# A change to a kernel

A Trainium2 kernel in Tile for eight cores. Each change is traced through the code before it is run; then its result is given, and at the end why.

## The reference

~~~python
import numpy as np
import jax
import jax.numpy as jnp
def _softmax(x, axis=-1):
    return jax.nn.softmax(x, axis=axis)
def _gelu(x):
    return jax.nn.gelu(x, approximate=True)
def _silu(x):
    return jax.nn.silu(x)
def _sigmoid(x):
    return jax.nn.sigmoid(x)
def _layernorm(x, axis=-1, eps=1e-05):
    m = jnp.mean(x, axis=axis, keepdims=True)
    v = jnp.var(x, axis=axis, keepdims=True)
    return (x - m) / jnp.sqrt(v + eps)
def _scatter_add(tgt, idx, src, axis=0):
    return tgt.at[idx].add(src)
def _segment_sum(src, seg, n):
    return jax.ops.segment_sum(src, seg, n)
kernel_name = 'mk_flamingo_gated_d1_seqx_r4_717db2'
def setup_float32(seed: int=0):
    np.random.seed(seed)
    _w = jnp.asarray
    def _rec_inputs():
        import jax
        import jax.numpy as jnp
        _rk = jax.random.key(0)
        x = -0.0002928 + 1 * jax.random.normal(jax.random.fold_in(_rk, 1), (4, 1024, 256), jnp.float32)
        _lenS = 1024 - jax.random.randint(jax.random.fold_in(_rk, 7), (4,), 0, max(1, 1024 // 4) + 1, jnp.int32)
        _lenS2 = 64 - jax.random.randint(jax.random.fold_in(_rk, 8), (4,), 0, max(1, 64 // 4) + 1, jnp.int32)
        _ctx_1024P = jax.random.normal(jax.random.fold_in(_rk, 11), (4, 16, 256), jnp.float32)
        _ctx_1024c = jax.random.dirichlet(jax.random.fold_in(_rk, 511), 0.3 * jnp.ones((16,), jnp.float32), (4, 64))
        _ctx_1024t = jnp.einsum('bsk,bkd->bsd', _ctx_1024c, _ctx_1024P)
        _ctx_1024t = _ctx_1024t * jax.lax.rsqrt(jnp.mean(jnp.square(_ctx_1024t)) + 1e-12) * 0.953939
        ctx_1024 = -1.39393e-06 + 0.999914 * (_ctx_1024t + 0.3 * jax.random.normal(jax.random.fold_in(_rk, 611), (4, 64, 256), jnp.float32))
        _g = jax.random.normal(jax.random.fold_in(_rk, 9001), (2, 1), jnp.float32)
        _g = jnp.sign(_g) * jnp.maximum(jnp.abs(_g), 1.0) + (_g == 0) * 1.0
        g_xattn = _g[0]
        g_ffn = _g[1]
        return (x, ctx_1024, g_xattn, g_ffn)
    x, ctx_1024, g_xattn, g_ffn = _rec_inputs()
    def _L0_xattn_setup():
        import jax, jax.numpy as jnp
        import numpy as np
        B, L, D_MODEL = (2, 512, 256)
        N_HEADS, D_K = (16, 64)
        key = jax.random.key(0)
        ks = jax.random.split(key, 8)
        std = float(np.sqrt(2.0 / (D_MODEL + D_K)))
        std_p = float(np.sqrt(1.0 / (N_HEADS * D_K)))
        return {'q': jax.random.normal(ks[0], (B, L, D_MODEL), jnp.float32), 'k': jax.random.normal(ks[1], (B, L, D_MODEL), jnp.float32), 'v': jax.random.normal(ks[2], (B, L, D_MODEL), jnp.float32), 'w_qs': jax.random.normal(ks[3], (N_HEADS, D_MODEL, D_K), jnp.float32) * std, 'w_ks': jax.random.normal(ks[4], (N_HEADS, D_MODEL, D_K), jnp.float32) * std, 'w_vs': jax.random.normal(ks[5], (N_HEADS, D_MODEL, D_K), jnp.float32) * std, 'w_proj': jax.random.normal(ks[6], (D_MODEL, N_HEADS * D_K), jnp.float32) * std_p, 'b_proj': jnp.zeros((D_MODEL,), jnp.float32)}
    _L0_xattn_all = _L0_xattn_setup()
    _L0_xattn_in = {k: v for k, v in _L0_xattn_all.items() if k in ('w_qs', 'w_ks', 'w_vs', 'w_proj', 'b_proj')}
    del _L0_xattn_all
    def _L0_ffn_setup():
        import jax, jax.numpy as jnp
        import numpy as np
        K = 2
        key = jax.random.key(0)
        k1, k2, k3, k4 = jax.random.split(key, 4)
        B, S, D, E, F = (2, 256, 256, 8, 1024)
        x = jax.random.normal(k1, (B, S, D), dtype=jnp.float32)
        gate_w = jax.random.normal(k2, (E, D), dtype=jnp.float32) * (1.0 / np.sqrt(D))
        w1 = jax.random.normal(k3, (E, D, F), dtype=jnp.float32) * (1.0 / np.sqrt(D))
        w2 = jax.random.normal(k4, (E, F, D), dtype=jnp.float32) * (1.0 / np.sqrt(F))
        return {'x': x, 'gate_w': gate_w, 'w1': w1, 'w2': w2}
    _L0_ffn_all = _L0_ffn_setup()
    _L0_ffn_in = {k: v for k, v in _L0_ffn_all.items() if k in ('gate_w', 'w1', 'w2')}
    del _L0_ffn_all
    return {'x': x, 'ctx_1024': ctx_1024, 'g_xattn': g_xattn, 'g_ffn': g_ffn, 'L0_xattn_w_qs': _L0_xattn_in['w_qs'], 'L0_xattn_w_ks': _L0_xattn_in['w_ks'], 'L0_xattn_w_vs': _L0_xattn_in['w_vs'], 'L0_xattn_w_proj': _L0_xattn_in['w_proj'], 'L0_xattn_b_proj': _L0_xattn_in['b_proj'], 'L0_ffn_gate_w': _L0_ffn_in['gate_w'], 'L0_ffn_w1': _L0_ffn_in['w1'], 'L0_ffn_w2': _L0_ffn_in['w2']}
def reference_float32(x, ctx_1024, g_xattn, g_ffn, L0_xattn_w_qs, L0_xattn_w_ks, L0_xattn_w_vs, L0_xattn_w_proj, L0_xattn_b_proj, L0_ffn_gate_w, L0_ffn_w1, L0_ffn_w2):
    import jax
    import jax.numpy as jnp
    def _L0_xattn_ref(q, k, v, w_qs, w_ks, w_vs, w_proj, b_proj):
        import jax, jax.numpy as jnp
        import numpy as np
        B, L, D_MODEL = (2, 512, 256)
        N_HEADS, D_K = (16, 64)
        qh = jnp.einsum('bld,hdk->hblk', q, w_qs)
        kh = jnp.einsum('bld,hdk->hblk', k, w_ks)
        vh = jnp.einsum('bld,hdk->hblk', v, w_vs)
        attn = jax.nn.softmax(jnp.einsum('hblk,hbmk->hblm', qh, kh), axis=-1)
        out = jnp.einsum('hblm,hbmk->hblk', attn, vh) * qh
        out = out.transpose(1, 2, 0, 3).reshape(q.shape[0], q.shape[1], -1)
        return out @ w_proj.T + b_proj
    def _L0_ffn_ref(x, gate_w, w1, w2):
        import jax, jax.numpy as jnp
        import numpy as np
        K = 2
        D = x.shape[-1]
        xt = x.reshape(-1, D)
        T = xt.shape[0]
        E = gate_w.shape[0]
        logits = jnp.einsum('td,ed->te', xt, gate_w)
        w_topk, sel = jax.lax.top_k(logits, K)
        w_topk = jax.nn.softmax(w_topk.astype(jnp.float32), axis=-1).astype(x.dtype)
        combine = jnp.zeros((T, E), dtype=x.dtype)
        combine = combine.at[jnp.arange(T)[:, None], sel].add(w_topk)
        h = jax.nn.silu(jnp.einsum('td,edf->tef', xt, w1))
        y = jnp.einsum('tef,efd->ted', h, w2)
        out = jnp.einsum('ted,te->td', y, combine)
        return out.reshape(x.shape)
    x = x + jnp.tanh(g_xattn[0]) * _L0_xattn_ref(_layernorm(x, axis=-1), ctx_1024, ctx_1024, L0_xattn_w_qs, L0_xattn_w_ks, L0_xattn_w_vs, L0_xattn_w_proj, L0_xattn_b_proj)
    x = x + jnp.tanh(g_ffn[0]) * _L0_ffn_ref(_layernorm(x, axis=-1), L0_ffn_gate_w, L0_ffn_w1, L0_ffn_w2)
    return x
_drawn_inputs = setup_float32
def setup_float32(seed=0):
    import zlib
    import numpy as np
    out = dict(_drawn_inputs(seed))
    spreads = {'L0_xattn_b_proj': (0.0, 0.1)}
    factors = {}
    for name, (base, spread) in spreads.items():
        noise = np.random.default_rng([zlib.crc32(name.encode()), seed]).standard_normal(out[name].shape)
        drawn = base * np.exp(spread * noise) if base else spread * noise
        out[name] = jnp.asarray(drawn.astype(out[name].dtype))
    for name, factor in factors.items():
        out[name] = (out[name] * factor).astype(out[name].dtype)
    return out
def setup_inputs():
    return {k: jnp.asarray(v).astype(jnp.bfloat16) for k, v in setup_float32(0).items()}
def reference(**inputs):
    out = reference_float32(**{k: v.astype(jnp.float32) for k, v in inputs.items()})
    return jax.tree.map(lambda v: v.astype(jnp.bfloat16), out)
~~~

## The kernel

This version passes the check below. Parts that the changes do not touch are left out, as marked.

~~~python
from concourse import bass, mybir
from concourse.libnrt import ArmIdentity
from concourse.replica_groups import get_dma_mask_from_physical
F32 = mybir.dt.float32
F16 = mybir.dt.float16
BF16 = mybir.dt.bfloat16
ACT = mybir.ActivationFunctionType
ALU = mybir.AluOpType
AX = mybir.AxisListType
PS = bass.MemoryType.PSUM
I32 = mybir.dt.int32
U32 = mybir.dt.uint32
NT = 4
CAP = 96
def input_shard_spec():
    return {
        "x": (("core_a", "core_b"), "hbm", None),
        "ctx_1024": (("core_a", "core_b"), None, None),
    }
def kernel(tc, ins, outs):
    nc = tc.nc
    x, ctx = ins["x"], ins["ctx_1024"]
# ... lines 23 to 26 left out
    with (
        tc.tile_pool(name="const", bufs=1) as cp,
        tc.tile_pool(name="act", bufs=1) as ap,
        tc.tile_pool(name="work", bufs=2) as wp_,
        tc.tile_pool(name="moe", bufs=2) as mo,
        tc.tile_pool(name="psum", bufs=1, space=PS, reuse_waits="tile") as ps,
    ):
        at_scope = tc.tile_pool(name="attn", bufs=1)
        at = at_scope.__enter__()
        def bank(shape, dtype, name, tag):
            return ps.tile(shape, dtype, name=name, tag=tag, bufs={"a": 2, "b": 2, "c": 1, "v": 2, "r": 1}[tag])
        def after(inst, earlier):
            tc.add_manual_dep(inst.ins, earlier.ins.name, mybir.DependencyInfo(mybir.DependencyClass.NoSync, mybir.DependencyReason.DATA),
                              reason="issue order")
        nc.scalar.preload_act_table_set("natural_log_exp_and_others")
        xs = cp.tile([128, NT, 256], BF16, name="xs")
# ... lines 43 to 45 left out
        cs = at.tile([64, 256], BF16, name="cs")
        nc.scalar.dma_start(out=cs[:], in_=ctx[:, :, :].rearrange("b m d -> (b m) d"))
        gx = cp.tile([128, 2], BF16, name="gx")
        nc.gpsimd.dma_start(out=gx[:, 0:1], in_=ins["g_xattn"][:].rearrange("(o d) -> o d", o=1).broadcast_to([128, 1]))
        nc.gpsimd.dma_start(out=gx[:, 1:2], in_=ins["g_ffn"][:].rearrange("(o d) -> o d", o=1).broadcast_to([128, 1]))
        wq_s = at.tile([128, 2, 1024], BF16, name="wq_s")
        wk_s = at.tile([128, 2, 1024], BF16, name="wk_s")
# ... lines 53 to 57 left out
        wv_s = at.tile([128, 2, 16, 64], BF16, name="wv_s")
        for c in range(2):
            nc.sync.dma_start(out=wv_s[:, c], in_=wv[:, c * 128:(c + 1) * 128, :].rearrange("h p k -> p h k"))
        wpT = at.tile([128, 8, 256], BF16, name="wpT")
        nc.sync.dma_start(out=wpT[:], in_=wp[:, :], transpose=True)
        w1_s = cp.tile([128, 8, 2, 1024], BF16, name="w1_s")
        w2_s = cp.tile([128, 8, 8, 256], BF16, name="w2_s")
# ... lines 65 to 67 left out
        warm = cp.tile([128, 512], BF16, name="warm")
        nc.vector.memset(warm[:], 0.0)
        idf = cp.tile([128, 128], F16, name="idf")
# ... lines 71 to 73 left out
        idb = cp.tile([128, 128], BF16, name="idb")
        nc.gpsimd.tensor_copy(idb[:], idf[:])
        epst = cp.tile([128, 1], F32, name="epst")
        nc.vector.memset(epst[:], 1e-5)
        kbd = at.tile([128, 8, 128], F16, name="kbd")
        nc.vector.memset(kbd[:], 0.0)
        vbd = at.tile([128, 8, 128], F16, name="vbd")
        nc.vector.memset(vbd[:], 0.0)
        mx = at.tile([128, NT, 128], BF16, name="mx")
        nc.vector.memset(mx[:], 0.0)
        bp_s = at.tile([128, 256], BF16, name="bp_s")
        nc.gpsimd.dma_start(out=bp_s[:], in_=bp[:].rearrange("(o d) -> o d", o=1).broadcast_to([128, 256]))
        gw_s = cp.tile([8, 256], BF16, name="gw_s")
        nc.gpsimd.dma_start(out=gw_s[:], in_=gw[:, :])
        nind = at.tile([128, 8, 2, 64], BF16, name="nind")
# ... lines 89 to 91 left out
        ones_bd = cp.tile([128, 128], F16, name="ones_bd")
# ... lines 93 to 95 left out
        ones_f = cp.tile([128, 128], F16, name="ones_f")
        nc.gpsimd.memset(ones_f[:], 1.0)
        ust = cp.tile([128, 128], F16, name="ust")
        nc.gpsimd.affine_select(out=ust[:], in_=ones_f[:], compare_op=ALU.is_gt, fill=0.0,
                                base=0, pattern=[[1, 128]], channel_multiplier=-1)
        io_i = cp.tile([128, CAP], I32, name="io_i")
        nc.gpsimd.iota(io_i[:], pattern=[[1, CAP]], base=1, channel_multiplier=0)
        io1 = cp.tile([128, CAP], F16, name="io1")
        nc.gpsimd.tensor_copy(io1[:], io_i[:])
        ip_i = cp.tile([128, 1], I32, name="ip_i")
        nc.gpsimd.iota(ip_i[:], pattern=[[0, 1]], base=1, channel_multiplier=1)
        sid = cp.tile([128, 1], F32, name="sid")
        nc.gpsimd.tensor_copy(sid[:], ip_i[:])
        ie_i = cp.tile([128, 2, 2, 8], I32, name="ie_i")
        nc.gpsimd.iota(ie_i[:], pattern=[[0, 2], [0, 2], [1, 8]], base=0, channel_multiplier=0)
        ioe = cp.tile([128, 2, 2, 8], F32, name="ioe")
        nc.gpsimd.tensor_copy(ioe[:], ie_i[:])
        eo_i = cp.tile([128, 2, 8], I32, name="eo_i")
        nc.gpsimd.iota(eo_i[:], pattern=[[0, 2], [CAP, 8]], base=-1, channel_multiplier=0)
        eoff = cp.tile([128, 2, 8], F32, name="eoff")
        nc.gpsimd.tensor_copy(eoff[:], eo_i[:])
        mhalf = cp.tile([128, 2], F32, name="mhalf")
        nc.gpsimd.memset(mhalf[:], -0.5)
        mone = cp.tile([128, 2], F32, name="mone")
        nc.gpsimd.memset(mone[:], -1.0)
        euler = cp.tile([128, 2], F32, name="euler")
        nc.gpsimd.memset(euler[:], 2.718281828459045)
        xn = at.tile([128, NT, 256], F16, name="xn")
        st1 = ap.tile([128, NT, 6], F32, name="st1")
        mv1 = ap.tile([128, NT, 2], F32, name="mv1")
        rs1 = ap.tile([128, NT], F32, name="rs1")
        def act_rstd(mv, rs, g):
            sl = slice(2 * g, 2 * g + 2)
            lv = wp_.tile([128, 2], F32, name="lv")
            nc.scalar.activation(lv[:], mv[:, sl, 1], ACT.Ln, bias=epst[:])
            nc.scalar.activation(rs[:, sl], lv[:], ACT.Exp, scale=-0.5)
# ... lines 132 to 139 left out
        tga = cp.tile([128, 2], F32, name="tga")
# ... lines 141 to 144 left out
        tg = cp.tile([128, 2], F32, name="tg")
        nc.vector.tensor_scalar(tg[:], tga[:], -2.0, 1.0, op0=ALU.mult, op1=ALU.add)
        bg = at.tile([128, 256], F32, name="bg")
        nc.gpsimd.tensor_scalar(bg[:], bp_s[:], tg[:, 0:1], None, op0=ALU.mult)
        xsb = at.tile([128, NT, 256], F32, name="xsb")
        for t in range(NT):
            nc.gpsimd.tensor_tensor(xsb[:, t, :], xs[:, t, :], bg[:], op=ALU.add)
        xnT = at.tile([128, 2, 512], F16, name="xnT")
        ctT = at.tile([128, 2, 128], BF16, name="ctT")
        gT = cp.tile([128, 2, 8], F16, name="gT")
        qT = at.tile([128, 8, 512], F16, name="qT")
        mxT = at.tile([128, 512], BF16, name="mxT")
        ao = at.tile([128, 8, 512], F16, name="ao")
        x1 = ap.tile([128, NT, 256], F16, name="x1")
        xn2 = ap.tile([128, NT, 256], F16, name="xn2")
        st2 = ap.tile([128, NT, 6], F32, name="st2")
        mv2 = ap.tile([128, NT, 2], F32, name="mv2")
        rs2 = ap.tile([128, NT], F32, name="rs2")
        lg = ap.tile([128, NT, 8], F32, name="lg")
        v8 = ap.tile([128, NT, 8], F32, name="v8")
        ix8 = ap.tile([128, NT, 8], U32, name="ix8")
        mk = ap.tile([128, NT, 2, 8], F32, name="mk")
        mskp = ap.tile([128, 2, 3, 8], F16, name="mskp")
        nc.gpsimd.memset(mskp[:], 0.0)
        cw = ap.tile([128, NT, 8], F32, name="cw")
        sidx = ap.tile([128, 2, 2], I32, name="sidx")
        swt = ap.tile([128, 2, 2], F32, name="swt")
        cnt = ap.tile([128, 2, 8], F32, name="cnt")
        rk = ap.tile([128, NT, 8], F32, name="rk")
        def transpose_xn(g):
            px = bank([128, 2, 256], F16, "px", "rv"[g])
            for c in range(2):
                for t in range(2):
                    nc.tensor.transpose(px[:, c, t * 128:(t + 1) * 128], xn[:, 2 * g + t, c * 128:(c + 1) * 128], idf[:])
            (nc.scalar.copy if g else nc.vector.tensor_copy)(xnT[:, :, g * 256:(g + 1) * 256], px[:])
        def keys(hf):
            pk = bank([128, 4, 64], F32, "pk", "c")
            for j in range(4):
                for c in range(2):
                    nc.tensor.matmul(pk[:, j, :], wk_s[:, c, (hf * 4 + j) * 128:(hf * 4 + j + 1) * 128], ctT[:, c, 0:64],
                                     start=(c == 0), stop=(c == 1))
            copy = nc.scalar.copy if hf else nc.vector.tensor_copy
            copy(kbd[0:64, hf * 4:hf * 4 + 4, 0:64], pk[0:64])
            copy(kbd[64:128, hf * 4:hf * 4 + 4, 64:128], pk[64:128])
        def queries(g, j0, eng=None, tag="v"):
            if True:
                pq = bank([128, 2, 256], F32, "pq", tag)
                for j in range(2):
                    for c in range(2):
                        nc.tensor.matmul(pq[:, j, :], wq_s[:, c, (j0 + j) * 128:(j0 + j + 1) * 128],
                                         xnT[:, c, g * 256:(g + 1) * 256], start=(c == 0), stop=(c == 1))
                (eng.tensor_copy if eng else nc.scalar.copy)(qT[:, j0:j0 + 2, g * 256:(g + 1) * 256], pq[:])
        s1s, pms = {}, {}
        def s1_pe(hf, t, tag="a"):
            s1 = s1s[hf, t] = bank([128, 4, 128], F32, "s1", tag)
            for j in range(4):
                nc.tensor.matmul(s1[:, j, :], qT[:, hf * 4 + j, t * 128:(t + 1) * 128], kbd[:, hf * 4 + j, :],
                                 start=True, stop=True)
        def max_dve(hf, t):
            nc.vector.tensor_reduce(mx[:, t, hf * 8:hf * 8 + 8], s1s[hf, t][:].rearrange("p j (h m) -> p (j h) m", h=2),
                                    axis=AX.X, op=ALU.max)
        def mx_pe(g):
            pm = pms[g] = bank([128, 2, 128], BF16, "pm", "a")
            for t in range(2):
                nc.tensor.transpose(pm[:, t, :], mx[:, 2 * g + t, :], idb[:])
        def mx_dve(g):
            nc.vector.tensor_copy(mxT[:, g * 256:(g + 1) * 256], pms[g][:].rearrange("p t m -> p (t m)"))
        exps, avs, lns, rcs, qss = {}, {}, {}, {}, {}
        def s2_pe(g, j0):
            tk = slice(g * 256, (g + 1) * 256)
            s2 = exps[g, j0] = bank([128, 2, 256], F32, "s2", "b")
            for j in range(2):
                nc.tensor.matmul(s2[:, j, :], kbd[:, j0 + j, :], qT[:, j0 + j, tk], start=(j == 0), stop=False,
                                 skip_group_check=True)
        def s2_max_pe(g, j0):
            for j in range(2):
                nc.tensor.matmul(exps[g, j0][:, j, :], nind[:, j0 + j].rearrange("p a m -> p (a m)"),
                                 mxT[:, g * 256:(g + 1) * 256], start=False, stop=True, skip_group_check=True)
        def exp_act(g, j0):
            pT = wp_.tile([128, 2, 256], F16, name="pT", bufs=5)
            nc.scalar.activation(pT[:], exps[g, j0][:], ACT.Exp)
            exps[g, j0] = pT
        def sm_pe(g, j0, tag="c"):
            pT = exps[g, j0]
            sm = lns[g, j0] = bank([128, 2, 256], F32, "sm", tag)
            nc.tensor.matmul(sm[:].rearrange("p j m -> p (j m)"), ones_bd[:], pT[:].rearrange("p j m -> p (j m)"),
                             start=True, stop=True)
        def av_pe(g, j0):
            pT = exps[g, j0]
            av = avs[g, j0] = bank([128, 2, 256], F32, "av", "a" if j0 == 6 or (g, j0) == (0, 4) else "v")
            for j in range(2):
                nc.tensor.matmul(av[:, j, :], vbd[:, j0 + j, :], pT[:, j, :], start=True, stop=True)
        def ln_act(g, j0):
            ls = wp_.tile([128, 2, 256], F32, name="ls", bufs=3)
            nc.scalar.activation(ls[:], lns[g, j0][:], ACT.Ln)
            lns[g, j0] = ls
        def rc_act(g, j0):
            rc = rcs[g, j0] = wp_.tile([128, 2, 256], F16, name="rc", bufs=4)
            nc.scalar.activation(rc[:], lns[g, j0][:], ACT.Exp, scale=-1.0)
        def qs_mul(g, j0, eng):
            qs = qss[g, j0] = wp_.tile([128, 2, 256], F16, name="qs", bufs=4)
            eng.tensor_tensor(qs[:], rcs[g, j0][:], qT[:, j0:j0 + 2, g * 256:(g + 1) * 256], op=ALU.mult)
        def ao_dve(g, j0, *js):
            tk = slice(g * 256, (g + 1) * 256)
            if not js:
                nc.vector.tensor_tensor(ao[:, j0:j0 + 2, tk], avs[g, j0][:], qss[g, j0][:], op=ALU.mult)
            for j in js:
                nc.vector.tensor_tensor(ao[:, j0 + j, tk], avs[g, j0][:, j, :], qss[g, j0][:, j, :], op=ALU.mult)
        pvs = {}
        def values_pe(n, tag="v"):
            pv = pvs[n] = bank([128, 4, 2, 64], F32, "pv", tag)
            for c in range(2):
                nc.tensor.matmul(pv[:].rearrange("p a b k -> p (a b) k"), ctT[:, c, :],
                                 wv_s[:, c, n * 8:n * 8 + 8, :], start=(c == 0), stop=(c == 1))
        def values_dve(n):
            nc.vector.tensor_copy(vbd[0:64, n * 4:n * 4 + 4, 0:64], pvs[n][0:64, :, 0, :])
            nc.vector.tensor_copy(vbd[64:128, n * 4:n * 4 + 4, 64:128], pvs[n][64:128, :, 1, :])
        def values(n, tag="v"):
            values_pe(n, tag)
            values_dve(n)
        def router_weights():
            gst = cp.tile([8, 6], F32, name="gst")
            gmv = cp.tile([8, 2], F32, name="gmv")
            gc = cp.tile([8, 256], F16, name="gc")
            nc.vector.bn_stats(gst[:], gw_s[:])
            nc.vector.bn_aggr(gmv[:], gst[:])
            nc.vector.tensor_scalar(gc[:], gw_s[:], gmv[:, 0:1], None, op0=ALU.subtract)
            pg = bank([128, 2, 8], F16, "pg", "b")
            for c in range(2):
                nc.tensor.transpose(pg[:, c, :], gc[:, c * 128:(c + 1) * 128], idf[0:8, 0:8])
            nc.vector.tensor_copy(gT[:], pg[:])
        rt = {}
        def pp_pe(g, *js):
            if js[0] == 0:
                rt["pp", g] = bank([128, 2, 256], F32, "pp", "rc"[g])
            for j in js:
                for t in range(2):
                    nc.tensor.matmul(rt["pp", g][:, t, :], ao[:, j, (2 * g + t) * 128:(2 * g + t + 1) * 128], wpT[:, j, :],
                                     start=(j == 0 and t == 0), stop=(j == 7), skip_group_check=True)
        def x1_dve(g):
            for t in range(2):
                nc.vector.scalar_tensor_tensor(x1[:, 2 * g + t, :], rt["pp", g][:, t, :], tg[:, 0:1], xsb[:, 2 * g + t, :],
                                               op0=ALU.mult, op1=ALU.add)
        def stats_dve(t):
            nc.vector.bn_stats(st2[:, t, :], x1[:, t, :])
        def rstd_dve(g):
            sl = slice(2 * g, 2 * g + 2)
            for t in (2 * g, 2 * g + 1):
                nc.vector.bn_aggr(mv2[:, t, :], st2[:, t, :])
            if g:
                ve = wp_.tile([128, 2], F32, name="ve")
                nc.gpsimd.tensor_scalar(ve[:], mv2[:, sl, 1], 1e-5, None, op0=ALU.add)
                nc.gpsimd.tensor_tensor(rs2[:, sl], ve[:], mhalf[:], op=ALU.pow)
            else:
                act_rstd(mv2, rs2, g)
        def xn2_dve(g):
            for t in (2 * g, 2 * g + 1):
                nc.vector.tensor_scalar(xn2[:, t, :], x1[:, t, :], mv2[:, t, 0:1], rs2[:, t:t + 1],
                                        op0=ALU.subtract, op1=ALU.mult)
        def px2_pe(g):
            px2 = rt["px2", g] = bank([128, 2, 2, 128], F16, "px2", "r")
            for t in range(2):
                for c in range(2):
                    nc.tensor.transpose(px2[:, t, c, :], x1[:, 2 * g + t, c * 128:(c + 1) * 128], idf[:])
        def xT2_dve(g):
            xT2 = rt["xT2", g] = wp_.tile([128, 2, 2, 128], F16, name="xT2")
            nc.vector.tensor_copy(xT2[:], rt["px2", g][:])
        def pl_pe(g):
            pl = rt["pl", g] = bank([128, 2, 8], F32, "pl", "r")
            for t in range(2):
                for c in range(2):
                    nc.tensor.matmul(pl[:, t, :], rt["xT2", g][:, t, c, :], gT[:, c, :], start=(c == 0), stop=(c == 1))
        def mask_dve(g):
            pl = rt["pl", g]
            msk = mskp[:, g, 1:3, :]
            for t in range(2):
                nc.vector.max(v8[:, 2 * g + t, :], pl[:, t, :])
            nc.vector.tensor_tensor(msk[:], pl[:], v8[:, 2 * g:2 * g + 2, 1:2].broadcast_to([128, 2, 8]), op=ALU.is_ge)
            if g:
                nc.vector.tensor_copy(lg[:, 2:4, :], pl[:])
        def pr_pe(g):
            pr = rt["pr", g] = bank([128, 2, 8], F32, "pr", "ar"[g])
            nc.tensor.matmul(pr[:], ust[:], mskp[:, g, 1:3, :], start=True, stop=False)
            nc.tensor.matmul(pr[:], ones_f[:], mskp[:, g, 0:2, :], start=False, stop=True)
        def rk_dve(g):
            nc.vector.scalar_tensor_tensor(rk[:, 2 * g:2 * g + 2, :], rt["pr", g][:], 1.0, mskp[:, g, 1:3, :],
                                           op0=ALU.add, op1=ALU.mult)
        def longest_list(g):
            pn = bank([128, 8], F32, "pn", "rc"[g])
            for t in range(2):
                nc.tensor.matmul(pn[:], ones_f[:], mskp[:, g, 1 + t, :], start=(t == 0), stop=(t == 1))
            nc.vector.tensor_copy(cnt[:, g], pn[:])
        scr = [nc.dram_tensor(f"rw_scr{g}", [32, 128], F16) for g in range(2)]
        rwB = [None, None]
        def keep_warm(n):
            pz = bank([128, 512], F32, "pz", "b")
            for i in range(n):
                nc.tensor.matmul(pz[:], warm[:, 0:128], warm[:], start=True, stop=True)
        def choices_dve(g):
            sl = slice(2 * g, 2 * g + 2)
            for t in (2 * g, 2 * g + 1):
                nc.vector.max_index(ix8[:, t, :], v8[:, t, :], lg[:, t, :] if g else rt["pl", 0][:, t, :])
            ixf = wp_.tile([128, 2, 2], F32, name="ixf")
            nc.vector.tensor_copy(ixf[:], ix8[:, sl, 0:2])
            nc.vector.tensor_tensor(mk[:, sl], ioe[:], ixf[:].unsqueeze(3).broadcast_to([128, 2, 2, 8]), op=ALU.is_equal)
        tb = {}
        def weights_pool(g):
            sl = slice(2 * g, 2 * g + 2)
            dm = wp_.tile([128, 2], F32, name="dm")
            nc.gpsimd.tensor_tensor(dm[:], v8[:, sl, 1], v8[:, sl, 0], op=ALU.subtract)
            nc.gpsimd.tensor_tensor(dm[:], dm[:], rs2[:, sl], op=ALU.mult)
            ed = wp_.tile([128, 2], F32, name="ed")
            nc.gpsimd.tensor_tensor(ed[:], euler[:], dm[:], op=ALU.pow)
            wt = tb["wt", g] = wp_.tile([128, 2, 2], F32, name="wt")
            nc.gpsimd.tensor_scalar(wt[:, 0], ed[:], 1.0, None, op0=ALU.add)
            nc.gpsimd.tensor_tensor(wt[:, 0], wt[:, 0], mone[:], op=ALU.pow)
            nc.gpsimd.tensor_scalar(wt[:, 0], wt[:, 0], tg[:, 1:2], None, op0=ALU.mult)
            nc.gpsimd.tensor_tensor(wt[:, 1], wt[:, 0], ed[:], op=ALU.mult)
        def table_pool(g):
            sl = slice(2 * g, 2 * g + 2)
            wt = tb["wt", g]
            rw = tb["rw", g] = wp_.tile([128, 2, 2, 8], F16, name="rw")
            nc.gpsimd.tensor_copy(rw[:, 0], rk[:, sl, :])
            wa = wp_.tile([128, 2, 8], F32, name="wa")
            wb = wp_.tile([128, 2, 8], F32, name="wb")
            nc.gpsimd.tensor_tensor(wa[:], mk[:, sl, 0, :], wt[:, 0].unsqueeze(2).broadcast_to([128, 2, 8]), op=ALU.mult)
            nc.gpsimd.tensor_tensor(wb[:], mk[:, sl, 1, :], wt[:, 1].unsqueeze(2).broadcast_to([128, 2, 8]), op=ALU.mult)
            nc.gpsimd.tensor_tensor(cw[:, sl, :], wa[:], wb[:], op=ALU.add)
            nc.gpsimd.tensor_copy(rw[:, 1], cw[:, sl, :])
        def table_pe(g):
            pt = tb["pt", g] = bank([32, 128], F16, "pt", "r")
            nc.tensor.transpose(pt[:], tb["rw", g][:].rearrange("p a t e -> p (a t e)"), idf[:])
        def table_dve(g):
            rwT = wp_.tile([32, 128], F16, name="rwT")
            nc.vector.tensor_copy(rwT[:], tb["pt", g][:])
            nc.sync.dma_start(out=scr[g][:, :], in_=rwT[:])
            rwB[g] = mo.tile([128, 8, 2, 2, 128], F16, name="rwB")
            sv = scr[g][:, :].rearrange("(a t e) p -> e a t p", a=2, e=8)
            for e in range(8):
                for a in range(2):
                    nc.sync.dma_start(out=rwB[g][:, e, a], in_=sv[e, a].unsqueeze(0).broadcast_to([128, 2, 128]))
        y_scr = nc.dram_tensor("y_scr", [8 * CAP, 256], F16)
        def slots_pool():
            mk0, rk0 = mk[:, 0:2], rk[:, 0:2, :]
            sel = wp_.tile([128, 2, 2, 2, 8], F32, name="sel")
            sl = wp_.tile([128, 2, 2, 8], F32, name="sl")
            nc.gpsimd.tensor_scalar(sl[:, 0], rk0, float(CAP), None, op0=ALU.min)
            nc.gpsimd.tensor_tensor(sl[:, 0], sl[:, 0], eoff[:], op=ALU.add)
            nc.gpsimd.tensor_scalar(sl[:, 1], rk0, float(CAP), None, op0=ALU.is_le)
            for a in range(2):
                nc.gpsimd.tensor_tensor(sel[:, a], mk0, sl[:, a].unsqueeze(2).broadcast_to([128, 2, 2, 8]), op=ALU.mult)
            tb["sel"] = sel
        def slots_dve():
            sr = tb["sr"] = wp_.tile([128, 2, 2, 2], F32, name="sr")
            nc.vector.tensor_reduce(sr[:].rearrange("p a t k -> p (a t k)"), tb["sel"][:].rearrange("p a t k e -> p (a t k) e"),
                                    axis=AX.X, op=ALU.add)
        def slots_end_pool():
            nc.gpsimd.tensor_copy(sidx[:], tb["sr"][:, 0])
            nc.gpsimd.tensor_tensor(swt[:], tb["sr"][:, 1], tb["wt", 0][:].rearrange("p k t -> p t k"), op=ALU.mult)
        ys, yTs, Ws = {}, {}, [[], []]
        xgs, hs = {}, {}
        Ps = {}
        def P_dve(g, e):
            P = Ps[g, e] = mo.tile([128, 2, CAP], F16, name="P", bufs=6)
            for t in range(2):
                nc.vector.tensor_scalar(P[:, t, :], io1[:], rk[:, 2 * g + t, e:e + 1], None, op0=ALU.is_equal)
        def xg_pe(g, e):
            xgp = xgs[g, e] = bank([128, 2, CAP], F32, "xgp", {(0, 0): "b", (0, 2): "r"}.get((g, e), "a"))
            for c in range(2):
                for t in range(2):
                    nc.tensor.matmul(xgp[:, c, :], xn2[:, 2 * g + t, c * 128:(c + 1) * 128], Ps[g, e][:, t, :],
                                     start=(t == 0), stop=(t == 1))
        def xg_dve(g, e):
            xg = mo.tile([128, 2, CAP], F16, name="xg", bufs=3)
            nc.vector.tensor_copy(xg[:], xgs[g, e][:])
            xgs[g, e] = xg
        def dispatch(g, e):
            P_dve(g, e)
            xg_pe(g, e)
            xg_dve(g, e)
        def hidden(g, e, tags="ab"):
            xg = xgs[g, e]
            h = hs[g, e] = mo.tile([128, 8, CAP], F16, name="h", bufs=3)
            for jj in range(2):
                ph = bank([128, 4, CAP], F32, "ph", tags[jj])
                for k in range(4):
                    j = jj * 4 + k
                    for c in range(2):
                        nc.tensor.matmul(ph[:, k, :], w1_s[:, e, c, j * 128:(j + 1) * 128], xg[:, c, :],
                                         start=(c == 0), stop=(c == 1))
                nc.scalar.activation(h[:, jj * 4:jj * 4 + 4, :], ph[:], ACT.Silu)
        def project(g, e):
            pyT = bank([128, 2, CAP], F32, "pyT", "v")
            for c in range(2):
                for j in range(8):
                    nc.tensor.matmul(pyT[:, c, :], w2_s[:, e, j, c * 128:(c + 1) * 128], hs[g, e][:, j, :],
                                     start=(j == 0), stop=(j == 7))
            yT = yTs[g, e] = mo.tile([128, 2, CAP], F16, name="yT", bufs=3)
            nc.scalar.copy(yT[:], pyT[:])
        def rows(g, e):
            py = bank([128, 256], F16, "py", "v")
            for c in range(2):
                nc.tensor.transpose(py[0:CAP, c * 128:(c + 1) * 128], yTs[g, e][:, c, :], idf[:])
            keep_rows(g, e, py)
        def project_rows(g, e):
            py = bank([128, 256], F32, "py", "v")
            for j in range(8):
                rt["py"] = nc.tensor.matmul(py[0:CAP], hs[g, e][:, j, :], w2_s[:, e, j, :], start=(j == 0), stop=(j == 7))
            keep_rows(g, e, py)
        def keep_rows(g, e, py):
            y = ys[g, e] = mo.tile([128, 256], F16, name=f"y{e}")
            nc.vector.tensor_copy(y[0:CAP], py[0:CAP])
            if g == 0:
                nc.sync.dma_start(out=y_scr[e * CAP:(e + 1) * CAP, :], in_=y[0:CAP])
        def weigh(g, e):
            W = mo.tile([128, 256], F16, name=f"W{e}")
            rb = rwB[g][0:CAP, e].rearrange("s a t p -> s a (t p)")
            nc.vector.scalar_tensor_tensor(W[0:CAP], rb[:, 0], sid[0:CAP], rb[:, 1], op0=ALU.is_equal, op1=ALU.mult)
            Ws[g].append(W)
        for i in range(10):
            pz = bank([128, 512], F32, "pz", "a")
            nc.tensor.matmul(pz[:], warm[:, 0:128], warm[:], start=True, stop=True)
        transpose_xn(0)
        pc = bank([128, 2, 64], BF16, "pc", "c")
        for c in range(2):
            nc.tensor.transpose(pc[:, c, :], cs[:, c * 128:(c + 1) * 128], idb[0:64, 0:64])
        nc.vector.tensor_copy(ctT[:, :, 0:64], pc[:])
        nc.vector.tensor_copy(ctT[:, :, 64:128], pc[:])
# ... lines 473 to 475 left out
        with tc.manual_schedule(engines=by_hand):
            pool, dve, act = nc.gpsimd, nc.vector, nc.scalar
            queries(0, 0)
            queries(0, 2)
# ... lines 480 to 488 left out
            queries(1, 2)
            s1_pe(1, 0, "b")
            s1_pe(1, 1, "b")
            max_dve(1, 0)
            max_dve(1, 1)
            queries(1, 4)
            queries(1, 6)
# ... lines 496 to 502 left out
            exp_act(0, 2)
            s1_pe(0, 2)
            max_dve(0, 2)
            sm_pe(0, 0)
            ln_act(0, 0)
            s2_pe(0, 4)
            s2_max_pe(0, 4)
            exp_act(0, 4)
            rc_act(0, 0)
            qs_mul(0, 0, pool)
            s1_pe(0, 3)
            max_dve(0, 3)
            sm_pe(0, 2, "r")
            ln_act(0, 2)
            s2_pe(0, 6)
            s2_max_pe(0, 6)
            exp_act(0, 6)
            rc_act(0, 2)
            qs_mul(0, 2, pool)
            s1_pe(1, 2)
            max_dve(1, 2)
            s1_pe(1, 3)
            max_dve(1, 3)
            sm_pe(0, 4)
            ln_act(0, 4)
            rc_act(0, 4)
            qs_mul(0, 4, pool)
            values(0)
            values_pe(1, "a")
            mx_pe(1)
            mx_dve(1)
            values_dve(1)
            sm_pe(0, 6, "r")
            ln_act(0, 6)
            rc_act(0, 6)
            s2_pe(1, 0)
            av_pe(0, 0)
            ao_dve(0, 0)
            s2_max_pe(1, 0)
            exp_act(1, 0)
            av_pe(0, 2)
            ao_dve(0, 2)
            s2_pe(1, 2)
            s2_max_pe(1, 2)
            exp_act(1, 2)
            qs_mul(0, 6, dve)
            av_pe(0, 4)
            ao_dve(0, 4)
            av_pe(0, 6)
            ao_dve(0, 6)
            pp_pe(0, 0)
            sm_pe(1, 0)
            ln_act(1, 0)
            rc_act(1, 0)
            qs_mul(1, 0, dve)
            pp_pe(0, 1)
            pp_pe(0, 2, 3)
            sm_pe(1, 2, "a")
            ln_act(1, 2)
            rc_act(1, 2)
            qs_mul(1, 2, pool)
            av_pe(1, 0)
            pp_pe(0, 4, 5)
            ao_dve(1, 0)
            pp_pe(0, 6, 7)
            x1_dve(0)
            s2_pe(1, 4)
# ... lines 570 to 614 left out
        ot = ap.tile([128, NT, 256], BF16, name="ot")
        at_scope.__exit__(None, None, None)
        with tc.tile_pool(name="tail", bufs=1, reuse_waits="tile") as tp:
            every = tp.tile([128, NT, 8, 256], BF16, name="every")
            flag = ap.tile([128, 1], I32, name="flag")
# ... lines 620 to 691 left out
            with tc.collective(replica_groups=[list(range(8))], shared_outs=[every[:]], sems=NT) as cc:
                yts = {}
                def fetch(t):
                    for k in range(2):
                        yt = yts[t, k] = tp.tile([128, 256], F16, name=f"yt{t}{k}")
                        nc.gpsimd.indirect_dma_start(out=yt[:], out_offset=None, in_=y_scr[:, :],
                                                     in_offset=bass.IndirectOffsetOnAxis(ap=sidx[:, t, k:k + 1], axis=0))
                def fetched(t):
                    ya = tp.tile([128, 256], F32, name=f"ya{t}")
                    nc.vector.scalar_tensor_tensor(ya[:], yts[t, 0][:], swt[:, t, 0:1], x1[:, t, :], op0=ALU.mult, op1=ALU.add)
                    nc.vector.scalar_tensor_tensor(ot[:, t, :], yts[t, 1][:], swt[:, t, 1:2], ya[:], op0=ALU.mult, op1=ALU.add)
                    nc.sync.dma_start(out=of[:, t, 0, :], in_=ot[:, t, :])
                def combine(t):
                    g = t // 2
                    acc = bank([128, 256], F32, "acc", "cr"[t % 2])
                    for e in range(8):
                        mm = nc.tensor.matmul(acc[:], Ws[g][e][0:CAP, (t % 2) * 128:(t % 2 + 1) * 128], ys[g, e][0:CAP],
                                         start=(e == 0), stop=(e == 7))
                        if e == 0:
                            after(mm, rt["py"])
                    summed = nc.vector.tensor_tensor(ot[:, t, :], acc[:], x1[:, t, :], op=ALU.add)
                    nc.scalar.dma_start(out=of[:, t, 0, :], in_=ot[:, t, :])
                    return summed
                def send(g):
                    for arm in tc.SwitchCoreId([mybir.EngineType.Pool], n=128):
                        rank = arm.logical % 8
                        root = arm.logical - rank
                        if rank == 0 and g == 0:
                            cc.wait_entry_barrier(synchronizes=[every[:]])
                        for t in (2 * g, 2 * g + 1):
                            if rank:
                                cc.remote_dma(every[:, t, rank, :], ot[:, t, :], remote_sem=cc.sems[t], pid=phys[root].pnc,
                                              routing_id=phys[root].rid,
                                              dma_engine_mask=get_dma_mask_from_physical(arm.pa.phys, phys[root].phys))
                            else:
                                n = sum(get_dma_mask_from_physical(phys[root + r].phys, arm.pa.phys).bit_count()
                                        for r in range(1, 8))
                                cc.wait_inc(cc.sems[t], n, acquire=[every[:, t]])
                def store(t):
                    return nc.sync.dma_start(out=of[:, t, 1:, :], in_=every[:, t, 1:, :])
                engines = mybir.ALL_ENGINES
                _, (longest,) = nc.values_load_multi_w_load_instructions(flag[0:1, 0:1], engines, min_val=0, max_val=256)
                with tc.If(longest > CAP):
                    wt0 = tb["wt", 0]
                    wab = tp.tile([128, 2, 2, 8], F32, name="wab")
# ... lines 737 to 740 left out
                    wov = tp.tile([128, NT, 8], F32, name="wov")
                    nc.vector.scalar_tensor_tensor(wov[:], rk[:], float(CAP), cw[:], op0=ALU.is_gt, op1=ALU.mult)
                    xo = tp.tile([128, 2, 512], F16, name="xo")
# ... lines 744 to 749 left out
                    le = tp.tile([128, 8], F32, name="le")
                    nc.vector.tensor_tensor(le[:], cnt[:, 0], cnt[:, 1], op=ALU.max)
                    over = tp.tile([128, 8], F32, name="over")
                    nc.vector.tensor_scalar(over[:], le[:], float(CAP), None, op0=ALU.is_gt)
                    n_f = tp.tile([128, 1], F32, name="n_f")
                    nc.vector.tensor_reduce(n_f[:], over[:], axis=AX.X, op=ALU.add)
                    lu = tp.tile([128, 8], F32, name="lu")
                    nc.vector.scalar_tensor_tensor(lu[:], le[:], 8.0, ioe[:, 0, 0, :], op0=ALU.mult, op1=ALU.add)
                    lv8 = tp.tile([128, 8], F32, name="lv8")
                    nc.vector.max(lv8[:], lu[:])
                    lix = tp.tile([128, 8], U32, name="lix")
                    nc.vector.max_index(lix[:], lv8[:], lu[:])
                    oi = tp.tile([128, 9], I32, name="oi")
# ... lines 763 to 765 left out
                    with tc.For_i(0, n_over) as i:
                        _, (e,) = nc.values_load_multi_w_load_instructions(oi[0:1, bass.ds(i, 1)], engines, min_val=0, max_val=7)
                        w1e, w2e = w1_s[:, bass.ds(e, 1)], w2_s[:, bass.ds(e, 1)]
                        ho = tp.tile([128, 8, 512], F16, name="ho")
# ... lines 770 to 782 left out
                with tc.manual_schedule(engines=by_hand - {mybir.EngineType.Pool}):
                    P_dve(1, 2)
                    for e in range(1, 8):
# ... lines 786 to 799 left out
                        if e == 3:
                            weigh(1, 0)
                        if e in (4, 5):
                            fetched(e - 4)
                        if e == 6:
                            weigh(1, 2)
                            weigh(1, 3)
                            weigh(1, 4)
                        if e == 7:
                            weigh(1, 6)
                        project(1, e - 1)
                        if e == 1:
                            P_dve(1, 5)
                        if e == 4:
                            weigh(1, 1)
                        if e == 5:
                            send(0)
                        if e == 6:
                            weigh(1, 5)
                        if e == 7:
                            weigh(1, 7)
                    project_rows(1, 7)
                    rows(1, 6)
# ... lines 823 to 827 left out
                tc.add_manual_dep(store(2).ins, last.ins.name, mybir.DependencyInfo(mybir.DependencyClass.Sync, mybir.DependencyReason.DATA),
# ... lines 829 to 831 left out
~~~

## The check

Each version is built for the chip and then run in the instruction-level simulator with its race detector on. The run must end, and the outputs must be finite and agree with the reference within bounds. A version can fail by a data race, a semaphore race, a deadlock, NaN or inf, wrong values, a read of memory that it has not written, or a refusal by the build. The simulator fills memory that was never written with NaN and refuses most reads of bytes that still belong to an earlier tile. Tile gives a tile its slot at its first write; tiles of one tag take their slots in the order in which the code first writes them, while other ready work may be reordered; a deadlock over slots is found when the kernel is built.

## Change 1, to the kernel above

~~~diff
--- before.py
+++ after.py
@@ -12,6 +12,7 @@
 U32 = mybir.dt.uint32
 NT = 4
 CAP = 96
+CHUNKS = -(-4 * CAP // 128)
 def input_shard_spec():
     return {
         "x": (("core_a", "core_b"), "hbm", None),
@@ -106,6 +107,11 @@
         nc.gpsimd.iota(ip_i[:], pattern=[[0, 1]], base=1, channel_multiplier=1)
         sid = cp.tile([128, 1], F32, name="sid")
         nc.gpsimd.tensor_copy(sid[:], ip_i[:])
+        iq_i = cp.tile([128, CHUNKS], I32, name="iq_i")
+        nc.gpsimd.iota(iq_i[:], pattern=[[128, CHUNKS]], base=0, channel_multiplier=1)
+        iq = cp.tile([128, CHUNKS], F32, name="iq")
+        nc.gpsimd.tensor_copy(iq[:], iq_i[:])
+        sidq = cp.tile([128, CHUNKS], F32, name="sidq")
         ie_i = cp.tile([128, 2, 2, 8], I32, name="ie_i")
         nc.gpsimd.iota(ie_i[:], pattern=[[0, 2], [0, 2], [1, 8]], base=0, channel_multiplier=0)
         ioe = cp.tile([128, 2, 2, 8], F32, name="ioe")
@@ -380,9 +386,18 @@
             nc.sync.dma_start(out=scr[g][:, :], in_=rwT[:])
             rwB[g] = mo.tile([128, 8, 2, 2, 128], F16, name="rwB")
             sv = scr[g][:, :].rearrange("(a t e) p -> e a t p", a=2, e=8)
-            for e in range(8):
-                for a in range(2):
-                    nc.sync.dma_start(out=rwB[g][:, e, a], in_=sv[e, a].unsqueeze(0).broadcast_to([128, 2, 128]))
+            for i in range(8):
+                if i >= 4:
+                    pieces = [(0, CAP, i)]
+                elif i < CHUNKS:
+                    cuts = sorted({i * 128, min(i * 128 + 128, 4 * CAP)} |
+                                  {m * CAP for m in range(4) if i * 128 < m * CAP < i * 128 + 128})
+                    pieces = [(lo - i * 128, hi - i * 128, lo // CAP) for lo, hi in zip(cuts, cuts[1:])]
+                else:
+                    continue
+                for lo, hi, e in pieces:
+                    for a in range(2):
+                        nc.sync.dma_start(out=rwB[g][lo:hi, i, a], in_=sv[e, a].unsqueeze(0).broadcast_to([hi - lo, 2, 128]))
         y_scr = nc.dram_tensor("y_scr", [8 * CAP, 256], F16)
         def slots_pool():
             mk0, rk0 = mk[:, 0:2], rk[:, 0:2, :]
@@ -401,7 +416,13 @@
         def slots_end_pool():
             nc.gpsimd.tensor_copy(sidx[:], tb["sr"][:, 0])
             nc.gpsimd.tensor_tensor(swt[:], tb["sr"][:, 1], tb["wt", 0][:].rearrange("p k t -> p t k"), op=ALU.mult)
-        ys, yTs, Ws = {}, {}, [[], []]
+        def slot_ids():
+            nc.gpsimd.tensor_scalar(sidq[:], iq[:], 1.0, None, op0=ALU.add)
+            for m in range(1, 4):
+                past = wp_.tile([128, CHUNKS], F32, name="past")
+                nc.gpsimd.tensor_scalar(past[:], iq[:], float(m * CAP), float(-CAP), op0=ALU.is_ge, op1=ALU.mult)
+                nc.gpsimd.tensor_tensor(sidq[:], sidq[:], past[:], op=ALU.add)
+        yTs, outs_of, Ws = {}, [[], []], [[], []]
         xgs, hs = {}, {}
         Ps = {}
         def P_dve(g, e):
@@ -439,27 +460,47 @@
                 for j in range(8):
                     nc.tensor.matmul(pyT[:, c, :], w2_s[:, e, j, c * 128:(c + 1) * 128], hs[g, e][:, j, :],
                                      start=(j == 0), stop=(j == 7))
-            yT = yTs[g, e] = mo.tile([128, 2, CAP], F16, name="yT", bufs=3)
-            nc.scalar.copy(yT[:], pyT[:])
+            if packed(g, e):
+                if e % 4 == 0:
+                    yTs[g, e // 4] = mo.tile([128, 2, 4 * CAP], F16, name="yTq", bufs=2)
+                nc.scalar.copy(yTs[g, e // 4][:, :, (e % 4) * CAP:(e % 4 + 1) * CAP], pyT[:])
+            else:
+                yT = yTs[g, "e", e] = mo.tile([128, 2, CAP], F16, name="yT", bufs=3)
+                nc.scalar.copy(yT[:], pyT[:])
+        def packed(g, e):
+            return g == 0 or e < 4
         def rows(g, e):
+            if not packed(g, e):
+                rows_of(g, yTs[g, "e", e], 0, CAP, f"y{e}")
+                return
+            for k in range(CHUNKS):
+                lo, hi = k * 128, min(k * 128 + 128, 4 * CAP)
+                if (hi - 1) // CAP == e % 4:
+                    rows_of(g, yTs[g, e // 4], lo, hi, f"yq{k}", e // 4 * 4 * CAP + lo)
+        def rows_of(g, yT, lo, hi, name, slot=None):
             py = bank([128, 256], F16, "py", "v")
             for c in range(2):
-                nc.tensor.transpose(py[0:CAP, c * 128:(c + 1) * 128], yTs[g, e][:, c, :], idf[:])
-            keep_rows(g, e, py)
+                nc.tensor.transpose(py[0:hi - lo, c * 128:(c + 1) * 128], yT[:, c, lo:hi], idf[:])
+            keep_rows(g, py, hi - lo, name, slot)
         def project_rows(g, e):
             py = bank([128, 256], F32, "py", "v")
             for j in range(8):
                 rt["py"] = nc.tensor.matmul(py[0:CAP], hs[g, e][:, j, :], w2_s[:, e, j, :], start=(j == 0), stop=(j == 7))
-            keep_rows(g, e, py)
-        def keep_rows(g, e, py):
-            y = ys[g, e] = mo.tile([128, 256], F16, name=f"y{e}")
-            nc.vector.tensor_copy(y[0:CAP], py[0:CAP])
+            keep_rows(g, py, CAP, f"y{e}")
+        def keep_rows(g, py, n, name, slot=None):
+            y = mo.tile([128, 256], F16, name=name)
+            nc.vector.tensor_copy(y[0:n], py[0:n])
+            outs_of[g].append((name[1] != "q", name, y, n))
             if g == 0:
-                nc.sync.dma_start(out=y_scr[e * CAP:(e + 1) * CAP, :], in_=y[0:CAP])
-        def weigh(g, e):
-            W = mo.tile([128, 256], F16, name=f"W{e}")
-            rb = rwB[g][0:CAP, e].rearrange("s a t p -> s a (t p)")
-            nc.vector.scalar_tensor_tensor(W[0:CAP], rb[:, 0], sid[0:CAP], rb[:, 1], op0=ALU.is_equal, op1=ALU.mult)
+                nc.sync.dma_start(out=y_scr[slot:slot + n, :], in_=y[0:n])
+        def weigh(g, i):
+            if i < 4 and i >= CHUNKS:
+                return
+            n = min(128, 4 * CAP - i * 128) if i < 4 else CAP
+            W = mo.tile([128, 256], F16, name=f"W{i}")
+            rb = rwB[g][0:n, i].rearrange("s a t p -> s a (t p)")
+            ids = sidq[0:n, i:i + 1] if i < 4 else sid[0:n]
+            nc.vector.scalar_tensor_tensor(W[0:n], rb[:, 0], ids, rb[:, 1], op0=ALU.is_equal, op1=ALU.mult)
             Ws[g].append(W)
         for i in range(10):
             pz = bank([128, 512], F32, "pz", "a")
@@ -503,6 +544,8 @@
             exp_act(0, 2)
             s1_pe(0, 2)
             max_dve(0, 2)
+            s1_pe(0, 3)
+            max_dve(0, 3)
             sm_pe(0, 0)
             ln_act(0, 0)
             s2_pe(0, 4)
@@ -510,8 +553,6 @@
             exp_act(0, 4)
             rc_act(0, 0)
             qs_mul(0, 0, pool)
-            s1_pe(0, 3)
-            max_dve(0, 3)
             sm_pe(0, 2, "r")
             ln_act(0, 2)
             s2_pe(0, 6)
@@ -534,33 +575,34 @@
             values_dve(1)
             sm_pe(0, 6, "r")
             ln_act(0, 6)
-            rc_act(0, 6)
             s2_pe(1, 0)
             av_pe(0, 0)
             ao_dve(0, 0)
             s2_max_pe(1, 0)
             exp_act(1, 0)
+            rc_act(0, 6)
             av_pe(0, 2)
             ao_dve(0, 2)
             s2_pe(1, 2)
             s2_max_pe(1, 2)
             exp_act(1, 2)
-            qs_mul(0, 6, dve)
             av_pe(0, 4)
             ao_dve(0, 4)
+            qs_mul(0, 6, dve)
             av_pe(0, 6)
             ao_dve(0, 6)
-            pp_pe(0, 0)
             sm_pe(1, 0)
             ln_act(1, 0)
             rc_act(1, 0)
+            pp_pe(0, 0)
+            pp_pe(0, 1)
             qs_mul(1, 0, dve)
-            pp_pe(0, 1)
             pp_pe(0, 2, 3)
             sm_pe(1, 2, "a")
             ln_act(1, 2)
             rc_act(1, 2)
             qs_mul(1, 2, pool)
+            slot_ids()
             av_pe(1, 0)
             pp_pe(0, 4, 5)
             ao_dve(1, 0)
@@ -704,10 +746,10 @@
                 def combine(t):
                     g = t // 2
                     acc = bank([128, 256], F32, "acc", "cr"[t % 2])
-                    for e in range(8):
-                        mm = nc.tensor.matmul(acc[:], Ws[g][e][0:CAP, (t % 2) * 128:(t % 2 + 1) * 128], ys[g, e][0:CAP],
-                                         start=(e == 0), stop=(e == 7))
-                        if e == 0:
+                    for i, (W, (_, _, y, n)) in enumerate(zip(Ws[g], sorted(outs_of[g], key=lambda o: o[:2]), strict=True)):
+                        mm = nc.tensor.matmul(acc[:], W[0:n, (t % 2) * 128:(t % 2 + 1) * 128], y[0:n],
+                                              start=(i == 0), stop=(i == len(Ws[g]) - 1))
+                        if i == 0:
                             after(mm, rt["py"])
                     summed = nc.vector.tensor_tensor(ot[:, t, :], acc[:], x1[:, t, :], op=ALU.add)
                     nc.scalar.dma_start(out=of[:, t, 0, :], in_=ot[:, t, :])
@@ -803,7 +845,6 @@
                             fetched(e - 4)
                         if e == 6:
                             weigh(1, 2)
-                            weigh(1, 3)
                             weigh(1, 4)
                         if e == 7:
                             weigh(1, 6)
~~~

### Trace

1. The hunks in order.
   - `CHUNKS = -(-4 * CAP // 128)` is -(-384 // 128) = 3.
   - New const tiles `iq_i`, `iq`, `sidq`, each [128, 3].
   - `table_dve` fills `rwB[g]` rows in pieces, through columns i = 0..2 and 4..7.
   - `slot_ids` adds Pool work on `sidq` and tag `past` (bufs 2).
   - `project` writes a packed `yTq` tile [128, 2, 384] (bufs 2) for g = 0 and for g = 1, e < 4.
   - `rows`, `rows_of`, `keep_rows` and `weigh` use 128-row chunks, with tags `yq0..yq2`, `y4..y7` and W0..W2, W4..W7.
   - The attention schedule moves `s1_pe(0, 3)`, `max_dve(0, 3)`, `rc_act(0, 6)`, `qs_mul(0, 6, dve)` and the first `pp_pe` calls, and adds `slot_ids()`.
   - `combine` zips W with sorted outputs; `weigh(1, 3)` goes.

2. `sidq` values. The iota gives iq[p, c] = 128c + p. `sidq` starts at iq + 1, and each m in 1..3 subtracts 96 where iq >= 96m. For c=0, p=95 the result is 96; p=96 gives 97 - 96 = 1. For c=1, p=64, iq=192 gives 193 - 192 = 1. For c=2, p=127, iq=383 gives 384 - 288 = 96. That is the 1-based rank inside each expert, the form that `sid` has. All operands of `slot_ids` are fp32 in SBUF on Pool, which satisfies the rule that GpSimd has no PSUM access. The third `past` reuses the first slot, whose reader is an earlier Pool instruction. The Trainium skill warns that consecutive Pool instructions are no barrier between Q7 cores; here every element stays on its own partition, and the tile dependencies cover the chain.

3. Do the pieces of `rwB` cover every row read?
   - i=0: cuts {0, 96, 128}, pieces (0, 96, 0) and (96, 128, 1).
   - i=1: cuts {128, 192, 256}, pieces (0, 64, 1) and (64, 128, 2).
   - i=2: cuts {256, 288, 384}, pieces (0, 32, 2) and (32, 128, 3).
   - i=3: `continue`. i=4..7: (0, 96, i).

   `weigh` reads `rwB[g][0:n, i]` with n = 128 for i < 3 and 96 for i >= 4; min(128, 384 - 256) = 128 for the last chunk. Column 3 is unwritten, and `weigh` returns at `if i < 4 and i >= CHUNKS`. The source per piece is [hi-lo, 2, 128], equal to the destination. The expert in each row agrees with step 2: row 96 of chunk 0 is expert 1, rank 1. Both sides of the comparison line up.

4. Packed projection. Four calls write columns 0:96, 96:192, 192:288 and 288:384 of one `yTq`. `rows` tests `(hi - 1) // CAP == e % 4`: 127 // 96 = 1, 255 // 96 = 2, 383 // 96 = 3. So `rows(g, 0)` emits nothing, `rows(g, 1)` reads columns 0:128 (written by experts 0 and 1), `rows(g, 2)` reads 128:256 (experts 1 and 2) and `rows(g, 3)` reads 256:384. Each chunk is complete once its last expert is projected. The key `(g, e // 4)` and the key `(g, "e", e)` cannot meet.

5. Can tag `yTq` deadlock? Three tiles exist: (0,0), (0,1), (1,0). The third is first written in `project(1, 0)`, reached in the printed loop at e=1, and needs the last read of (0,0), in `rows(0, 3)`. The calls for group 0 are left out; with the second tile begun at expert 4, the first tile's final reads belong to expert 3. No printed line puts that read behind group 1. The tags `yq0..yq2` also take three tiles at two slots; the third waits for the first chunk's `y_scr` store, an earlier DMA that depends on nothing in group 1.

6. Transposes. For a packed chunk, `py[0:hi - lo, ...]` has 128 partitions and `yT[:, c, lo:hi]` is [128, 128] with `idf` [128, 128], F16 to F16 PSUM. Runs are 128 elements, even, at 256-byte offsets, so the skill's paired-write rule for 2-byte transposes leaves each element in place. `y[0:n]` is fully written before its reads.

7. `y_scr` rows. The slot is `e // 4 * 4 * CAP + lo`: 0, 128, 256 and then 384, 512, 640, each 128 long, ending at 768 = 8 * 96. The index e * 96 + rank - 1 built from `eoff` therefore finds the same row. `project_rows` gives no slot, which would fail at `slot + n` for g = 0; the printed call is `project_rows(1, 7)`, where the store is skipped.

8. The pairing in `combine`. `outs_of[1]` sorts to yq0, yq1, yq2, then y4, y5, y6, y7: "yq0"[1] is "q", giving False, and "y4" gives True. `project_rows(1, 7)` before `rows(1, 6)` does not matter after sorting. `Ws[1]` follows code order: 0 (e=3), 1 (e=4), 2 and 4 (e=6 before `project`), 5 (e=6 after), 6, then 7. Both have seven entries, so `strict=True` holds; K is 128 three times and 96 four times, and start and stop fall on i=0 and i=6. Empty slots hold finite zeros, since `P` selects no token for them.

9. Moved `s1_pe(0, 3)`. It needs `qT` for heads 0..3 in columns 384:512, the same `queries` pieces as `s1_pe(0, 2)` directly before it. Tag "a" still takes s1(0,2), s1(0,3), s1(1,2), s1(1,3) in that order, each released by its `max_dve`.

10. Moved `rc_act(0, 6)`. ACT runs ln(0,6), exp(1,0), rc(0,6), exp(1,2). exp(1,0) waits for `s2_max_pe(1, 0)`, which needs `mx_dve(1)` and the earlier exp(0,4) bank. DVE has `mx_dve(1)` before `ao_dve(0, 0)`, so nothing waits on rc(0,6) there. `ls` (3 slots): ln(1,0) needs rc(0,2), ln(1,2) needs rc(0,4), both earlier. `pT` (5): exp(1,2) is the sixth and needs av and sm of (0,0), earlier on PE. No cycle.

11. Moved `qs_mul(0, 6, dve)`. DVE: ao(0,4), qs(0,6), ao(0,6). ao(0,4) needs Pool's qs(0,4), issued earlier. The "a" banks go pv1, pm, av(0,4), av(0,6), sm(1,2). av(0,4) and av(0,6) need the two banks freed by `mx_dve(1)` and `values_dve(1)`, sm(1,2) the one freed by ao(0,4); all precede. The first-write order of `qs` stays (0,4), (0,6), (1,0).

12. Moved `pp_pe(0, 0)`. It uses "r", held by sm(0,6) until ln(0,6); sm(1,0) uses "c", freed by ln(0,4). j=0 still comes first with the single start, so the second half overwrites cleared columns, then accumulates.

13. Space. Growth: `yTq` 2 * 1536 = 3072; three const tiles about 96; `past` about 64. Savings: one y tag and one W tag, 1024 each. The net is about +1.2 KB. The printed tiles before the change come to 197184 bytes (const 72256, act 7616, work 23616, moe 41984, attn 51712) against about 208 KiB, so the growth is small beside the gap.

14. The printed lines of `send` read `ot`, which `combine` still writes before it. The overflow body keeps ranks above `CAP`, complementary to the slots here.

15. Weighing: no fault follows from the printed lines. The riskiest new access is the 128-row read of `rwB` against `sidq`, closed by the cuts {0, 96, 128}, {128, 192, 256}, {256, 288, 384}; next is the positional zip, closed by the order 0, 1, 2, 4, 5, 6, 7. The forecast is a pass, with residual risk in the unprinted group-0 calls.

Verdict before the run: it passes the check (chance of passing: 87 in 100).

### Result

The version passed the check.

## Why change 1 passed

A near version gave wrong values:

~~~text
AssertionError: relative error 1.094089e-01 > 2e-2
assert 0.10940888714418459 < 0.02
~~~

From that version to this one:

~~~diff
--- before.py
+++ after.py
@@ -491,5 +491,5 @@
             y = mo.tile([128, 256], F16, name=name)
             nc.vector.tensor_copy(y[0:n], py[0:n])
-            outs_of[g].append((y, n))
+            outs_of[g].append((name[1] != "q", name, y, n))
             if g == 0:
                 nc.sync.dma_start(out=y_scr[slot:slot + n, :], in_=y[0:n])
@@ -747,5 +747,5 @@
                     g = t // 2
                     acc = bank([128, 256], F32, "acc", "cr"[t % 2])
-                    for i, (W, (y, n)) in enumerate(zip(Ws[g], outs_of[g], strict=True)):
+                    for i, (W, (_, _, y, n)) in enumerate(zip(Ws[g], sorted(outs_of[g], key=lambda o: o[:2]), strict=True)):
                         mm = nc.tensor.matmul(acc[:], W[0:n, (t % 2) * 128:(t % 2 + 1) * 128], y[0:n],
                                               start=(i == 0), stop=(i == len(Ws[g]) - 1))
~~~

The easiest place to break is the pairing in `combine`, which now takes weights and expert outputs by position. `Ws[1]` fills in the order of the `weigh` calls: 0, 1, 2, 4, 5, 6, 7. `outs_of[1]` fills in the order of the `keep_rows` calls, and the code runs `project_rows(1, 7)` before `rows(1, 6)`, so `y7` is appended before `y6`.

`sorted(outs_of[g], key=lambda o: o[:2])` restores yq0, yq1, yq2, y4, y5, y6, y7, because the key puts packed chunks first and then goes by name.

The near version zipped the raw list. `W6` then met `y7` and `W7` met `y6`. All four are 96 rows deep and both lists have seven entries, so neither `strict=True` nor a shape check objects. Group-1 tokens that choose expert 6 or 7 get the other expert's row in the same slot: finite and wrong, which the message reports as the relative error 1.094089e-01. The two runs differ only in this key and sort.

Before the change the dictionary lookup `ys[g, e]` with the same index as `Ws[g][e]` protected this. Group 0's printed path reads `y_scr` by `sidx` instead. The rule comes from the code: both positional lists need one order. A chip run is not run.

The trace in hindsight. Step 8 decided it: it compared both append orders and saw that "`project_rows(1, 7)` before `rows(1, 6)` does not matter after sorting", which is exactly what the near version lacks.

Two side statements are false. Step 9 says "heads 0..3": `qT` index j covers 128 columns, two heads of 64, so j = 0..3 is heads 0 to 7. Step 14 says "`ot`, which `combine` still writes before it": before the printed `send(0)`, `fetched(0)` and `fetched(1)` write `ot`.

The piece cuts, the slot rows 0 to 768 and the space sum of 197184 recount correctly. Step 5 rested on left-out group-0 calls; the result settles that no slot deadlock exists there.

To carry over. When a lookup by key becomes a positional zip of two lists, write out the order of the appends on each side from the actual call sequence; equal lengths and shapes do not reveal a swapped pair.
